# A change to a kernel

A Trainium2 kernel in Tile for eight cores. Each change is traced through the code before it is run; then its result is given, and at the end why.

## The inputs

From the reference program:

~~~python
kernel_name = 'mk_adj_preln_d1_adj_128_a03a24'
_drawn_inputs = setup_float32
def setup_float32(seed: int = 0):
    np.random.seed(seed)
    _w = jnp.asarray
    def _rec_inputs():
        import jax
        import jax.numpy as jnp
        _gk = jax.random.key(0)
        x = -0.000929 + 1 * jax.random.normal(jax.random.fold_in(_gk, 1), (8192, 128), jnp.float32)
        _a = jax.random.bernoulli(jax.random.fold_in(_gk, 2), 0.000976562, (8192, 8192))
        _a = jnp.logical_or(_a, jnp.eye(8192, dtype=bool))
        _af = _a.astype(jnp.float32)
        _af = _af * jax.random.uniform(jax.random.fold_in(_gk, 3), (8192, 8192), jnp.float32, 0.05, 1e+09)
        adj = _af
        return x, adj
    x, adj = _rec_inputs()
    def _L0_gnn_setup():
        import jax, jax.numpy as jnp
        import numpy as np
        N, F_IN, F_OUT, H = (8192, 128, 128, 4)
        NEG = -1000000000.0
        key = jax.random.key(0)
        k1, k2, k3, k4, k5 = jax.random.split(key, 5)
        x = jax.random.normal(k1, (N, F_IN), dtype=jnp.float32)
        edge = jax.random.uniform(k2, (N, N)) < 0.05
        mask = jnp.where(edge, 0.0, NEG).astype(jnp.float32)
        def xavier(k, shape, fan_in, fan_out):
            lim = float(np.sqrt(6.0 / (fan_in + fan_out)))
            return jax.random.uniform(k, shape, minval=-lim, maxval=lim, dtype=jnp.float32)
        W = xavier(k3, (H, F_IN, F_OUT), F_IN, F_OUT)
        a_src = xavier(k4, (H, F_OUT), F_OUT, 1)
        a_tgt = xavier(k5, (H, F_OUT), F_OUT, 1)
        return {'x': x, 'mask': mask, 'W': W, 'a_src': a_src, 'a_tgt': a_tgt}
    _L0_gnn_all = _L0_gnn_setup()
    _L0_gnn_in = {k: v for k, v in _L0_gnn_all.items() if k in ('W', 'a_src', 'a_tgt', )}
    del _L0_gnn_all
    return {
        "x": x,
        "adj": adj,
        "L0_gnn_W": _L0_gnn_in["W"],
        "L0_gnn_a_src": _L0_gnn_in["a_src"],
        "L0_gnn_a_tgt": _L0_gnn_in["a_tgt"],
    }
def setup_float32(seed=0):
    import zlib
    import numpy as np
    out = dict(_drawn_inputs(seed))
    spreads = {}
    factors = {}
    for name, (base, spread) in spreads.items():
        noise = np.random.default_rng([zlib.crc32(name.encode()), seed]).standard_normal(out[name].shape)
        drawn = base * np.exp(spread * noise) if base else spread * noise
        out[name] = jnp.asarray(drawn.astype(out[name].dtype))
    for name, factor in factors.items():
        out[name] = (out[name] * factor).astype(out[name].dtype)
    return out
def setup_inputs():
    return {k: jnp.asarray(v).astype(jnp.bfloat16) for k, v in setup_float32(0).items()}
~~~

## The kernel

This version passes the check below.

~~~python
from contextlib import ExitStack
from concourse import mybir, masks
import concourse.bass as bass
from concourse.kernels.custom_comms.mesh import tile_mesh_allgather_device
dt = mybir.dt
AF = mybir.ActivationFunctionType
ALU = mybir.AluOpType
AX = mybir.AxisListType
GROUPS = [list(range(8))]
NC = 8
RT = 8
H = 4
BW = 112
SW = 64
def input_shard_spec():
    rows = ("core_a", "core_b", "hbm")
    return {"x": (rows, None), "adj": (rows, None)}
def is_v(ps, c, jt, hh):
    return False
def kernel(tc, ins, outs):
    nc = tc.nc
    f32, bf, f16 = dt.float32, dt.bfloat16, dt.float16
    x, adj = ins["x"], ins["adj"]
    Wd, asd, atd = ins["L0_gnn_W"], ins["L0_gnn_a_src"], ins["L0_gnn_a_tgt"]
    out = outs[0]
    with (
        tc.sbuf_pool(name="const", bufs=1) as cp,
        tc.sbuf_pool(name="work", bufs=2) as wp,
        tc.psum_pool(name="xps", bufs=2) as xp,
        tc.psum_pool(name="accps", bufs=1) as accp,
        ExitStack() as stack,
    ):
        prostack = ExitStack()
        pr = prostack.enter_context(tc.sbuf_pool(name="pro", bufs=1))
        xj = pr.tile([128, RT, 128], bf, name="xj")
        xo = cp.tile([128, RT, 128], bf, name="xo")
        wsb = cp.tile([128, H, 128], bf, name="wsb")
        abc = pr.tile([128, 2 * H, 128], bf, name="abc")
        nc.sync.dma_start(out=xj[:], in_=x[:, :].rearrange("(b p) f -> p b f", p=128))
        nc.scalar.dma_start(out=wsb[:], in_=Wd[:, :, :].rearrange("h f o -> f h o"))
        nc.scalar.dma_start(out=abc[:, 0:H, :], in_=asd[:, :].unsqueeze(0).to_broadcast([128, H, 128]))
        nc.scalar.dma_start(out=abc[:, H:2 * H, :], in_=atd[:, :].unsqueeze(0).to_broadcast([128, H, 128]))
        nc.sync.dma_start(out=xo[:], in_=x[:, :].rearrange("(p b) f -> p b f", p=128))
        adjt = [cp.tile([128, 10, 1024], bf, name=f"adj{k}") for k in range(2)]
        def load_adj(g):
            t = adjt[g % 2]
            c = g % NC
            cols = slice(c * 1024, c * 1024 + 1024)
            for hf in range(2):
                r0 = hf * 512
                nc.sync.dma_start(
                    out=t[0:BW, hf * 5:hf * 5 + 4, :],
                    in_=adj[r0:r0 + 448, cols].rearrange("(b p) j -> p b j", p=BW),
                )
                nc.sync.dma_start(out=t[0:SW, hf * 5 + 4, :], in_=adj[r0 + 448:r0 + 512, cols])
            return t
        idf = pr.tile([128, 128], f32, name="idf")
        idb = cp.tile([128, 128], bf, name="idb")
        idh = cp.tile([128, 128], f16, name="idh")
        ones = pr.tile([128, 128], f32, name="ones")
        masks.make_identity(nc, idf[:])
        nc.vector.tensor_copy(out=idb[:], in_=idf[:])
        nc.vector.tensor_copy(out=idh[:], in_=idf[:])
        nc.vector.memset(ones[:], 1.0)
        for k in range(2):
            eng = nc.vector if k == 0 else nc.gpsimd
            eng.memset(adjt[k][SW:128, :, :], 1.0)
        aug = cp.tile([128, H, 2, 512], bf, name="aug")
        nc.gpsimd.memset(aug[:], 0.0)
        nc.gpsimd.tensor_copy(
            out=aug[0:BW, :, :, 0:448].rearrange("p h s (b k) -> p (h s) b k", b=4),
            in_=idb[0:BW, 0:BW].unsqueeze(1).unsqueeze(1).to_broadcast([BW, 2 * H, 4, BW]),
        )
        nc.gpsimd.tensor_copy(
            out=aug[0:SW, :, :, 448:512].rearrange("p h s k -> p (h s) k"),
            in_=idb[0:SW, 0:SW].unsqueeze(1).to_broadcast([SW, 2 * H, SW]),
        )
        payt = cp.tile([128, 576], f32, name="payt")
        pay0 = payt[:, 0:512].bitcast(bf)
        xs = pr.tile([128, RT], f32, name="xs")
        xc = pr.tile([128, RT, 128], f32, name="xc")
        sq = pr.tile([128, RT, 128], f32, name="sq")
        vs = pr.tile([128, RT], f32, name="vs")
        nc.vector.tensor_reduce(out=xs[:], in_=xj[:], op=ALU.add, axis=AX.X)
        nc.vector.tensor_scalar(out=xs[:], in0=xs[:], scalar1=1.0 / 128, scalar2=None, op0=ALU.mult)
        nc.vector.tensor_tensor(out=xc[:], in0=xj[:], in1=xs[:].unsqueeze(2).to_broadcast([128, RT, 128]), op=ALU.subtract)
        nc.vector.tensor_tensor(out=sq[:], in0=xc[:], in1=xc[:], op=ALU.mult)
        nc.vector.tensor_reduce(out=vs[:], in_=sq[:], op=ALU.add, axis=AX.X)
        nc.vector.tensor_scalar(out=vs[:], in0=vs[:], scalar1=1.0 / 128, scalar2=1e-5, op0=ALU.mult, op1=ALU.add)
        nc.scalar.activation(vs[:], vs[:], AF.Sqrt)
        nc.vector.reciprocal(out=vs[:], in_=vs[:])
        for b in range(RT):
            nc.vector.tensor_scalar(out=pay0[:, b * 128:b * 128 + 128], in0=xc[:, b, :], scalar1=vs[:, b:b + 1], scalar2=0.0, op0=ALU.mult, op1=ALU.max)
        prod = pr.tile([128, H, 128], f32, name="prod")
        wst = pr.tile([128, 2 * H], f32, name="wst")
        wstb = pr.tile([128, 2 * H], bf, name="wstb")
        for k in range(2):
            nc.vector.tensor_tensor(out=prod[:], in0=wsb[:], in1=abc[:, k * H:(k + 1) * H, :], op=ALU.mult)
            nc.vector.tensor_reduce(out=wst[:, k * H:(k + 1) * H], in_=prod[:], op=ALU.add, axis=AX.X)
        nc.vector.tensor_copy(out=wstb[:], in_=wst[:])
        wrep = pr.tile([128, H, 128], bf, name="wrep")
        nc.vector.tensor_copy(out=wrep[:], in_=wst[:, 0:H].unsqueeze(2).to_broadcast([128, H, 128]))
        hT = cp.tile([128, 1024], bf, name="hT")
        hTp = xp.tile([128, 1024], bf, name="X")
        for b in range(RT):
            nc.tensor.transpose(hTp[:, b * 128:b * 128 + 128], pay0[:, b * 128:b * 128 + 128], idb[:])
        nc.vector.tensor_copy(out=hT[:], in_=hTp[:])
        stp = xp.tile([128, RT, 2 * H], f32, name="X")
        for b in range(RT):
            nc.tensor.matmul(stp[:, b, :], hT[:, b * 128:b * 128 + 128], wstb[:], start=(b == 0), stop=True, skip_group_check=True)
        nc.vector.tensor_copy(out=payt[:, 512:576], in_=stp[:].rearrange("p b k -> p (b k)"))
        allt = cp.tile([128, NC, 576], f32, name="allt")
        all0 = allt[:, :, 0:512].bitcast(bf)
        tile_mesh_allgather_device(tc, allt[:], payt[:], "R p f -> S p R f", replica_groups=GROUPS)
        s08 = cp.tile([128, H, 1024], f16, name="s08")
        srow = pr.tile([1, H, 2, 512], bf, name="srow")
        for h in range(H):
            sp = xp.tile([128, 1024], f32, name="X")
            for hf in range(2):
                nc.tensor.matmul(sp[:, hf * 512:hf * 512 + 512], wrep[:, h, :], hT[:, hf * 512:hf * 512 + 512])
            nc.scalar.activation(s08[:, h, :], sp[:], AF.Copy, scale=0.8)
            nc.scalar.activation(srow[0:1, h, :, :].rearrange("p s k -> p (s k)"), sp[0:1, :], AF.Copy, scale=0.2)
        nc.scalar.dma_start(out=aug[BW:BW + 1, :, :, 0:448], in_=srow[:, :, :, 0:448])
        nc.scalar.dma_start(out=aug[SW:SW + 1, :, :, 448:512], in_=srow[:, :, :, 448:512])
        NJ = NC * RT
        stall = pr.tile([128, NJ, 2 * H], f32, name="stall")
        nc.vector.tensor_copy(
            out=stall[:].rearrange("p (r b) k -> p r (b k)", r=NC),
            in_=allt[:, :, 512:576],
        )
        smx = pr.tile([128, H], f32, name="smx")
        nc.vector.tensor_reduce(out=smx[:], in_=stall[:, :, 0:H].rearrange("p j k -> p k j"), op=ALU.max, axis=AX.X)
        smp = xp.tile([H, 128], f32, name="X")
        nc.tensor.transpose(smp[:], smx[:], idf[:])
        sm1 = pr.tile([H, 1], f32, name="sm1")
        nc.vector.tensor_reduce(out=sm1[:], in_=smp[:], op=ALU.max, axis=AX.X)
        sm2 = pr.tile([H, 128], f32, name="sm2")
        nc.vector.tensor_scalar(out=sm2[:], in0=ones[0:H, :], scalar1=sm1[:, 0:1], scalar2=None, op0=ALU.mult)
        smb = xp.tile([128, H], f32, name="X")
        nc.tensor.matmul(smb[:], sm2[:], idf[0:H, 0:H])
        smaxb = pr.tile([128, H], f32, name="smaxb")
        nc.vector.tensor_copy(out=smaxb[:], in_=smb[:])
        tcol = stall[:, :, H:2 * H]
        nthr = cp.tile([128, NJ, H], f32, name="nthr")
        nc.vector.tensor_scalar(out=nthr[:], in0=tcol, scalar1=-0.8, scalar2=None, op0=ALU.mult)
        zt = pr.tile([128, NJ, H], f32, name="zt")
        base = cp.tile([128, NJ, H], f32, name="base")
        nc.vector.tensor_tensor(out=zt[:], in0=tcol, in1=smaxb[:].unsqueeze(1).to_broadcast([128, NJ, H]), op=ALU.add)
        nc.vector.scalar_tensor_tensor(out=zt[:], in0=zt[:], scalar=0.2, in1=zt[:], op0=ALU.mult, op1=ALU.max)
        nc.vector.tensor_tensor(out=base[:], in0=tcol, in1=zt[:], op=ALU.subtract)
        prostack.close()
        wtp = stack.enter_context(tc.sbuf_pool(name="wts", bufs=17, reuse_waits="tile"))
        amax = cp.tile([128, NJ], f32, name="amax")
        bias = cp.tile([128, NJ, H], f32, name="bias")
        lsum = cp.tile([128, 2, NJ, 2], f32, name="lsum")
        racc = cp.tile([128, 1024], f32, name="racc")
        def col_max(g, t):
            c = g % NC
            t1 = wp.tile([128, 4, 1024], bf, name="t1", bufs=1)
            nc.vector.tensor_tensor(out=t1[0:BW], in0=t[0:BW, 0:4, :], in1=t[0:BW, 5:9, :], op=ALU.max)
            nc.vector.tensor_tensor(out=t1[0:BW, 0:2, :], in0=t1[0:BW, 0:2, :], in1=t1[0:BW, 2:4, :], op=ALU.max)
            nc.vector.tensor_tensor(out=t1[0:BW, 0, :], in0=t1[0:BW, 0, :], in1=t1[0:BW, 1, :], op=ALU.max)
            for k in (4, 9):
                nc.vector.tensor_tensor(out=t1[0:SW, 0, :], in0=t1[0:SW, 0, :], in1=t[0:SW, k, :], op=ALU.max)
            tp = xp.tile([128, RT, BW], bf, name="X")
            for b in range(RT):
                nc.tensor.transpose(tp[:, b, :], t1[0:BW, 0, b * 128:b * 128 + 128], idb[0:BW, 0:BW])
            js = slice(c * RT, c * RT + RT)
            nc.vector.tensor_reduce(out=amax[:, js], in_=tp[:], op=ALU.max, axis=AX.X)
            nc.vector.tensor_tensor(out=bias[:, js, :], in0=base[:, js, :], in1=amax[:, js].unsqueeze(2).to_broadcast([128, RT, H]), op=ALU.subtract)
        def tiles(ps, c, jt, t):
            j = c * RT + jt
            w = wtp.tile([128, 2, 1024], bf, name="w")
            for hh in range(2):
                h = 2 * ps + hh
                X = xp.tile([128, 1024], f32, name="X")
                v = is_v(ps, c, jt, hh)
                if not v:
                    y = wp.tile([128, 1024], f16, name="y", bufs=3)
                    nc.vector.tensor_scalar(out=y[:], in0=s08[:, h, :], scalar1=nthr[:, j, h:h + 1], scalar2=None, op0=ALU.max)
                    for hf in range(2):
                        nc.tensor.matmul(X[:, hf * 512:hf * 512 + 512], idh[:], y[:, hf * 512:hf * 512 + 512], start=True, stop=True, skip_group_check=True)
                for hf in range(2):
                    for b in range(5):
                        k, n = (BW + 1, BW) if b < 4 else (SW + 1, SW)
                        o = hf * 512 + b * BW
                        nc.tensor.matmul(
                            X[:, o:o + n], t[0:k, hf * 5 + b, jt * 128:jt * 128 + 128], aug[0:k, h, hf, b * BW:b * BW + n],
                            start=(v and b == 0), stop=True, skip_group_check=True,
                        )
                src = X
                if v:
                    src = wp.tile([128, 1024], f32, name="xv", bufs=2)
                    nc.vector.scalar_tensor_tensor(out=src[:], in0=s08[:, h, :], scalar=nthr[:, j, h:h + 1], in1=X[:], op0=ALU.max, op1=ALU.add)
                nc.scalar.activation(w[:, hh, :], src[:], AF.Exp, bias=bias[:, j, h:h + 1], accum_out=lsum[:, ps, j, hh:hh + 1])
            return w
        def exchange(ps, c):
            js = slice(c * RT, c * RT + RT)
            pay = wp.tile([128, RT, 2, 2], f32, name="pay")
            nc.vector.tensor_copy(out=pay[:, :, :, 0], in_=amax[:, js].unsqueeze(2).to_broadcast([128, RT, 2]))
            nc.vector.tensor_copy(out=pay[:, :, :, 1], in_=lsum[:, ps, js, :])
            ev = wp.tile([128, NC, RT * 4], f32, name="ev")
            tile_mesh_allgather_device(tc, ev[:], pay[:].rearrange("p a b k -> p (a b k)"), "R p f -> S p R f", replica_groups=GROUPS)
            e4 = ev[:].rearrange("p r (q k) -> p r q k", k=2)
            Q = 2 * RT
            mx = wp.tile([128, Q], f32, name="mx")
            nc.vector.tensor_reduce(out=mx[:], in_=e4[:, :, :, 0].rearrange("p r q -> p q r"), op=ALU.max, axis=AX.X)
            d = wp.tile([128, NC + 1, Q], f32, name="d")
            nc.vector.tensor_tensor(out=d[:, 0:NC, :], in0=e4[:, :, :, 0], in1=mx[:].unsqueeze(1).to_broadcast([128, NC, Q]), op=ALU.subtract)
            nc.vector.tensor_tensor(out=d[:, NC, :], in0=pay[:].rearrange("p a b k -> p (a b) k")[:, :, 0], in1=mx[:], op=ALU.subtract)
            nc.scalar.activation(d[:], d[:], AF.Exp)
            el = wp.tile([128, NC, Q], f32, name="el")
            nc.vector.tensor_tensor(out=el[:], in0=d[:, 0:NC, :], in1=e4[:, :, :, 1], op=ALU.mult)
            lg = wp.tile([128, Q], f32, name="lg")
            nc.vector.tensor_reduce(out=lg[:], in_=el[:].rearrange("p r q -> p q r"), op=ALU.add, axis=AX.X)
            nc.vector.reciprocal(out=lg[:], in_=lg[:])
            cc = wp.tile([128, RT, 2], f32, name="cc")
            nc.vector.tensor_tensor(out=cc[:].rearrange("p a b -> p (a b)"), in0=lg[:], in1=d[:, NC, :], op=ALU.mult)
            hc = wp.tile([128, RT, 2, 128], bf, name="hc")
            for jt in range(RT):
                for hh in range(2):
                    nc.vector.tensor_scalar(out=hc[:, jt, hh, :], in0=all0[:, c, jt * 128:jt * 128 + 128], scalar1=cc[:, jt, hh:hh + 1], scalar2=None, op0=ALU.mult)
            return hc
        acc = {}
        def main(g, jt, hc, w):
            ps, c = divmod(g, NC)
            if ps not in acc:
                acc[ps] = accp.tile([128, 2, 1024], f32, name="acc")
            for hh in range(2):
                for hf in range(2):
                    nc.tensor.matmul(
                        acc[ps][:, hh, hf * 512:hf * 512 + 512], hc[:, jt, hh, :], w[:, hh, hf * 512:hf * 512 + 512],
                        start=(c == 0 and jt == 0), stop=(c == NC - 1 and jt == RT - 1),
                    )
        def finish(ps):
            for hh in range(2):
                h = 2 * ps + hh
                z = wp.tile([128, 1024], bf, name="z")
                nc.vector.tensor_copy(out=z[:], in_=acc[ps][:, hh, :])
                v = xp.tile([128, RT, 128], f32, name="X")
                for b in range(RT):
                    zb = z[:].rearrange("f (p b) -> f b p", b=RT)
                    hb = hT[:].rearrange("f (p b) -> f b p", b=RT)
                    nc.tensor.matmul(v[:, b, :], zb[:, b, :], wsb[:, h, :], start=(b % 4 == 0), stop=False, skip_group_check=True)
                    nc.tensor.matmul(v[:, b, :], hb[:, b, :], idb[:], start=False, stop=True, skip_group_check=True)
                vf = v[:].rearrange("p b o -> p (b o)")
                mn = wp.tile([128, 1024], f32, name="mn", bufs=1)
                nc.vector.tensor_scalar(out=mn[:], in0=vf, scalar1=0.0, scalar2=None, op0=ALU.min)
                nc.scalar.activation(mn[:], mn[:], AF.Exp)
                if h == 0:
                    nc.vector.scalar_tensor_tensor(out=racc[:], in0=vf, scalar=0.0, in1=mn[:], op0=ALU.max, op1=ALU.add)
                else:
                    nc.vector.scalar_tensor_tensor(out=mn[:], in0=vf, scalar=0.0, in1=mn[:], op0=ALU.max, op1=ALU.add)
                    nc.vector.tensor_tensor(out=racc[:], in0=racc[:], in1=mn[:], op=ALU.add)
        G = 2 * NC
        prev = None
        for g in range(G):
            ps, c = divmod(g, NC)
            t = load_adj(g)
            if ps == 0:
                col_max(g, t)
            ws = []
            for jt in range(RT):
                if prev is not None:
                    main(g - 1, jt, prev[0], prev[1][jt])
                ws.append(tiles(ps, c, jt, t))
            hc = exchange(ps, c)
            if g == NC:
                finish(0)
            prev = (hc, ws)
        for jt in range(RT):
            main(G - 1, jt, prev[0], prev[1][jt])
        finish(1)
        stack.close()
        fp = stack.enter_context(tc.sbuf_pool(name="finp", bufs=1, reuse_waits="tile"))
        res = cp.tile([128, 1024], bf, name="res")
        nc.vector.tensor_scalar(out=racc[:], in0=racc[:], scalar1=0.25, scalar2=-1.0, op0=ALU.mult, op1=ALU.add)
        nc.vector.tensor_tensor(out=res[:], in0=racc[:], in1=xo[:].rearrange("p b f -> p (b f)"), op=ALU.add)
        fin = fp.tile([128, NC, 1024], bf, name="fin")
        tile_mesh_allgather_device(tc, fin[:], res[:], "R p f -> S p R f", replica_groups=GROUPS)
        nc.sync.dma_start(out=out[:, :].rearrange("(r p b) f -> p r (b f)", r=NC, p=128), in_=fin[:])
~~~

## The check

Each version is built for the chip and then run in the instruction-level simulator with its race detector on. The run must end, and the outputs must be finite and agree with the reference within bounds. A version can fail by a data race, a semaphore race, a deadlock, NaN or inf, wrong values, a read of memory that it has not written, or a refusal by the build. The simulator fills memory that was never written with NaN and refuses most reads of bytes that still belong to an earlier tile. Tile gives a tile its slot at its first write; tiles of one tag take their slots in the order in which the code first writes them, while other ready work may be reordered; a deadlock over slots is found when the kernel is built.

## Change 1, to the kernel above

~~~diff
--- before.py
+++ after.py
@@ -15,8 +15,11 @@
 def input_shard_spec():
     rows = ("core_a", "core_b", "hbm")
     return {"x": (rows, None), "adj": (rows, None)}
-def is_v(ps, c, jt, hh):
-    return False
+SIZES0 = (8,) * 8
+SIZES1 = (8,) * 7 + (4, 2, 2)
+LAG = 2
+def is_v(ps, j, hh):
+    return ((2 * j + hh) * 3) % 10 >= 3
 def kernel(tc, ins, outs):
     nc = tc.nc
     f32, bf, f16 = dt.float32, dt.bfloat16, dt.float16
@@ -62,9 +65,12 @@
         nc.vector.tensor_copy(out=idb[:], in_=idf[:])
         nc.vector.tensor_copy(out=idh[:], in_=idf[:])
         nc.vector.memset(ones[:], 1.0)
+        onesb = pr.tile([1, 1024], bf, name="onesb")
+        nc.vector.memset(onesb[:], 1.0)
         for k in range(2):
-            eng = nc.vector if k == 0 else nc.gpsimd
-            eng.memset(adjt[k][SW:128, :, :], 1.0)
+            nc.scalar.dma_start(out=adjt[k][BW:BW + 1, :, :], in_=onesb[:].unsqueeze(1).to_broadcast([1, 10, 1024]))
+            for q in (4, 9):
+                nc.scalar.dma_start(out=adjt[k][SW:SW + 1, q, :], in_=onesb[:])
         aug = cp.tile([128, H, 2, 512], bf, name="aug")
         nc.gpsimd.memset(aug[:], 0.0)
         nc.gpsimd.tensor_copy(
@@ -75,22 +81,25 @@
             out=aug[0:SW, :, :, 448:512].rearrange("p h s k -> p (h s) k"),
             in_=idb[0:SW, 0:SW].unsqueeze(1).to_broadcast([SW, 2 * H, SW]),
         )
-        payt = cp.tile([128, 576], f32, name="payt")
-        pay0 = payt[:, 0:512].bitcast(bf)
-        xs = pr.tile([128, RT], f32, name="xs")
-        xc = pr.tile([128, RT, 128], f32, name="xc")
-        sq = pr.tile([128, RT, 128], f32, name="sq")
-        vs = pr.tile([128, RT], f32, name="vs")
-        nc.vector.tensor_reduce(out=xs[:], in_=xj[:], op=ALU.add, axis=AX.X)
-        nc.vector.tensor_scalar(out=xs[:], in0=xs[:], scalar1=1.0 / 128, scalar2=None, op0=ALU.mult)
-        nc.vector.tensor_tensor(out=xc[:], in0=xj[:], in1=xs[:].unsqueeze(2).to_broadcast([128, RT, 128]), op=ALU.subtract)
-        nc.vector.tensor_tensor(out=sq[:], in0=xc[:], in1=xc[:], op=ALU.mult)
-        nc.vector.tensor_reduce(out=vs[:], in_=sq[:], op=ALU.add, axis=AX.X)
-        nc.vector.tensor_scalar(out=vs[:], in0=vs[:], scalar1=1.0 / 128, scalar2=1e-5, op0=ALU.mult, op1=ALU.add)
-        nc.scalar.activation(vs[:], vs[:], AF.Sqrt)
-        nc.vector.reciprocal(out=vs[:], in_=vs[:])
-        for b in range(RT):
-            nc.vector.tensor_scalar(out=pay0[:, b * 128:b * 128 + 128], in0=xc[:, b, :], scalar1=vs[:, b:b + 1], scalar2=0.0, op0=ALU.mult, op1=ALU.max)
+        hpay = cp.tile([128, 1024], bf, name="hpay")
+        stpay = cp.tile([128, 64], f32, name="stpay")
+        pay0 = hpay[:]
+        bst = pr.tile([128, RT, 6], f32, name="bst")
+        mv = pr.tile([128, RT, 2], f32, name="mv")
+        rstd = pr.tile([128, RT], f32, name="rstd")
+        hn = pr.tile([128, RT, 128], bf, name="hn")
+        for b in range(RT):
+            nc.vector.bn_stats(out=bst[:, b, :], in_=xj[:, b, :])
+        for b in range(RT):
+            nc.vector.bn_aggr(out=mv[:, b, :], in_=bst[:, b, :])
+        nc.vector.tensor_scalar(out=rstd[:], in0=mv[:, :, 1], scalar1=1e-5, scalar2=None, op0=ALU.add)
+        nc.scalar.activation(rstd[:], rstd[:], AF.Sqrt)
+        nc.vector.reciprocal(out=rstd[:], in_=rstd[:])
+        warm = pr.tile([128, 1], f32, name="warm")
+        nc.scalar.activation(warm[:], rstd[:, 0:1], AF.Exp, scale=0.0)
+        for b in range(RT):
+            nc.vector.tensor_scalar(out=hn[:, b, :], in0=xj[:, b, :], scalar1=mv[:, b, 0:1], scalar2=rstd[:, b:b + 1], op0=ALU.subtract, op1=ALU.mult)
+        nc.vector.tensor_scalar(out=pay0, in0=hn[:].rearrange("p b f -> p (b f)"), scalar1=0.0, scalar2=None, op0=ALU.max)
         prod = pr.tile([128, H, 128], f32, name="prod")
         wst = pr.tile([128, 2 * H], f32, name="wst")
         wstb = pr.tile([128, 2 * H], bf, name="wstb")
@@ -98,7 +107,7 @@
             nc.vector.tensor_tensor(out=prod[:], in0=wsb[:], in1=abc[:, k * H:(k + 1) * H, :], op=ALU.mult)
             nc.vector.tensor_reduce(out=wst[:, k * H:(k + 1) * H], in_=prod[:], op=ALU.add, axis=AX.X)
         nc.vector.tensor_copy(out=wstb[:], in_=wst[:])
-        wrep = pr.tile([128, H, 128], bf, name="wrep")
+        wrep = cp.tile([128, H, 128], bf, name="wrep")
         nc.vector.tensor_copy(out=wrep[:], in_=wst[:, 0:H].unsqueeze(2).to_broadcast([128, H, 128]))
         hT = cp.tile([128, 1024], bf, name="hT")
         hTp = xp.tile([128, 1024], bf, name="X")
@@ -108,51 +117,43 @@
         stp = xp.tile([128, RT, 2 * H], f32, name="X")
         for b in range(RT):
             nc.tensor.matmul(stp[:, b, :], hT[:, b * 128:b * 128 + 128], wstb[:], start=(b == 0), stop=True, skip_group_check=True)
-        nc.vector.tensor_copy(out=payt[:, 512:576], in_=stp[:].rearrange("p b k -> p (b k)"))
-        allt = cp.tile([128, NC, 576], f32, name="allt")
-        all0 = allt[:, :, 0:512].bitcast(bf)
-        tile_mesh_allgather_device(tc, allt[:], payt[:], "R p f -> S p R f", replica_groups=GROUPS)
+        nc.vector.tensor_copy(out=stpay[:], in_=stp[:].rearrange("p b k -> p (b k)"))
+        all0 = cp.tile([128, NC, 1024], bf, name="all0")
+        allst = cp.tile([128, NC, 64], f32, name="allst")
+        tile_mesh_allgather_device(tc, allst[:], stpay[:], "R p f -> S p R f", replica_groups=GROUPS, stream="st")
+        tile_mesh_allgather_device(tc, all0[:], hpay[:], "R p f -> S p R f", replica_groups=GROUPS, stream="h")
         s08 = cp.tile([128, H, 1024], f16, name="s08")
-        srow = pr.tile([1, H, 2, 512], bf, name="srow")
-        for h in range(H):
-            sp = xp.tile([128, 1024], f32, name="X")
-            for hf in range(2):
-                nc.tensor.matmul(sp[:, hf * 512:hf * 512 + 512], wrep[:, h, :], hT[:, hf * 512:hf * 512 + 512])
-            nc.scalar.activation(s08[:, h, :], sp[:], AF.Copy, scale=0.8)
-            nc.scalar.activation(srow[0:1, h, :, :].rearrange("p s k -> p (s k)"), sp[0:1, :], AF.Copy, scale=0.2)
-        nc.scalar.dma_start(out=aug[BW:BW + 1, :, :, 0:448], in_=srow[:, :, :, 0:448])
-        nc.scalar.dma_start(out=aug[SW:SW + 1, :, :, 448:512], in_=srow[:, :, :, 448:512])
+        smx = cp.tile([128, H], f32, name="smx")
+        srow = cp.tile([1, 2, 2, 512], bf, name="srow")
+        def score_rows(ps):
+            for h in (2 * ps, 2 * ps + 1):
+                sp = xp.tile([128, 1024], f32, name="X")
+                for hf in range(2):
+                    nc.tensor.matmul(sp[:, hf * 512:hf * 512 + 512], wrep[:, h, :], hT[:, hf * 512:hf * 512 + 512])
+                nc.scalar.activation(s08[:, h, :], sp[:], AF.Copy, scale=0.8)
+                nc.vector.tensor_scalar(out=srow[0:1, h % 2, :, :].rearrange("p s k -> p (s k)"), in0=sp[0:1, :], scalar1=0.2, scalar2=None, op0=ALU.mult)
+                nc.vector.tensor_reduce(out=smx[:, h:h + 1], in_=sp[:], op=ALU.max, axis=AX.X)
+            hs = slice(2 * ps, 2 * ps + 2)
+            nc.scalar.dma_start(out=aug[BW:BW + 1, hs, :, 0:448], in_=srow[:, :, :, 0:448])
+            nc.scalar.dma_start(out=aug[SW:SW + 1, hs, :, 448:512], in_=srow[:, :, :, 448:512])
+        score_rows(0)
         NJ = NC * RT
-        stall = pr.tile([128, NJ, 2 * H], f32, name="stall")
-        nc.vector.tensor_copy(
-            out=stall[:].rearrange("p (r b) k -> p r (b k)", r=NC),
-            in_=allt[:, :, 512:576],
-        )
-        smx = pr.tile([128, H], f32, name="smx")
-        nc.vector.tensor_reduce(out=smx[:], in_=stall[:, :, 0:H].rearrange("p j k -> p k j"), op=ALU.max, axis=AX.X)
-        smp = xp.tile([H, 128], f32, name="X")
-        nc.tensor.transpose(smp[:], smx[:], idf[:])
-        sm1 = pr.tile([H, 1], f32, name="sm1")
-        nc.vector.tensor_reduce(out=sm1[:], in_=smp[:], op=ALU.max, axis=AX.X)
-        sm2 = pr.tile([H, 128], f32, name="sm2")
-        nc.vector.tensor_scalar(out=sm2[:], in0=ones[0:H, :], scalar1=sm1[:, 0:1], scalar2=None, op0=ALU.mult)
-        smb = xp.tile([128, H], f32, name="X")
-        nc.tensor.matmul(smb[:], sm2[:], idf[0:H, 0:H])
-        smaxb = pr.tile([128, H], f32, name="smaxb")
-        nc.vector.tensor_copy(out=smaxb[:], in_=smb[:])
-        tcol = stall[:, :, H:2 * H]
         nthr = cp.tile([128, NJ, H], f32, name="nthr")
-        nc.vector.tensor_scalar(out=nthr[:], in0=tcol, scalar1=-0.8, scalar2=None, op0=ALU.mult)
-        zt = pr.tile([128, NJ, H], f32, name="zt")
         base = cp.tile([128, NJ, H], f32, name="base")
-        nc.vector.tensor_tensor(out=zt[:], in0=tcol, in1=smaxb[:].unsqueeze(1).to_broadcast([128, NJ, H]), op=ALU.add)
-        nc.vector.scalar_tensor_tensor(out=zt[:], in0=zt[:], scalar=0.2, in1=zt[:], op0=ALU.mult, op1=ALU.max)
-        nc.vector.tensor_tensor(out=base[:], in0=tcol, in1=zt[:], op=ALU.subtract)
+        def thresholds(c0, c1, ps):
+            n = (c1 - c0) * RT
+            js = slice(c0 * RT, c1 * RT)
+            hs = slice(2 * ps, 2 * ps + 2)
+            tcol = allst[:, c0:c1, :].rearrange("p r (b k) -> p (r b) k", k=2 * H)[:, :, H + 2 * ps:H + 2 * ps + 2]
+            zt = wp.tile([128, NJ, 2], f32, name="zt", bufs=1)
+            nc.vector.tensor_scalar(out=nthr[:, js, hs], in0=tcol, scalar1=-0.8, scalar2=None, op0=ALU.mult)
+            nc.vector.tensor_tensor(out=zt[:, 0:n, :], in0=tcol, in1=smx[:, hs].unsqueeze(1).to_broadcast([128, n, 2]), op=ALU.add)
+            nc.vector.scalar_tensor_tensor(out=zt[:, 0:n, :], in0=zt[:, 0:n, :], scalar=0.2, in1=zt[:, 0:n, :], op0=ALU.mult, op1=ALU.max)
+            nc.vector.tensor_tensor(out=base[:, js, hs], in0=tcol, in1=zt[:, 0:n, :], op=ALU.subtract)
+        thresholds(0, 1, 0)
         prostack.close()
         wtp = stack.enter_context(tc.sbuf_pool(name="wts", bufs=17, reuse_waits="tile"))
         amax = cp.tile([128, NJ], f32, name="amax")
-        bias = cp.tile([128, NJ, H], f32, name="bias")
-        lsum = cp.tile([128, 2, NJ, 2], f32, name="lsum")
         racc = cp.tile([128, 1024], f32, name="racc")
         def col_max(g, t):
             c = g % NC
@@ -167,17 +168,23 @@
                 nc.tensor.transpose(tp[:, b, :], t1[0:BW, 0, b * 128:b * 128 + 128], idb[0:BW, 0:BW])
             js = slice(c * RT, c * RT + RT)
             nc.vector.tensor_reduce(out=amax[:, js], in_=tp[:], op=ALU.max, axis=AX.X)
-            nc.vector.tensor_tensor(out=bias[:, js, :], in0=base[:, js, :], in1=amax[:, js].unsqueeze(2).to_broadcast([128, RT, H]), op=ALU.subtract)
-        def tiles(ps, c, jt, t):
-            j = c * RT + jt
+        def open_group(ps, j0, n):
+            js, hs = slice(j0, j0 + n), slice(2 * ps, 2 * ps + 2)
+            bias = wp.tile([128, RT, 2], f32, name="bias")
+            pay = wp.tile([128, 2, RT, 2], f32, name="pay")
+            nc.vector.tensor_tensor(out=bias[:, 0:n, :], in0=base[:, js, hs], in1=amax[:, js].unsqueeze(2).to_broadcast([128, n, 2]), op=ALU.subtract)
+            nc.vector.tensor_scalar(out=pay[:, 0, 0:n, :], in0=bias[:, 0:n, :], scalar1=-1.0, scalar2=None, op0=ALU.mult)
+            return bias, pay
+        def tiles(ps, j, t, q, bias, pay):
+            jt = j % RT
             w = wtp.tile([128, 2, 1024], bf, name="w")
             for hh in range(2):
                 h = 2 * ps + hh
                 X = xp.tile([128, 1024], f32, name="X")
-                v = is_v(ps, c, jt, hh)
+                v = is_v(ps, j, hh)
                 if not v:
                     y = wp.tile([128, 1024], f16, name="y", bufs=3)
-                    nc.vector.tensor_scalar(out=y[:], in0=s08[:, h, :], scalar1=nthr[:, j, h:h + 1], scalar2=None, op0=ALU.max)
+                    nc.gpsimd.tensor_scalar(out=y[:], in0=s08[:, h, :], scalar1=60000.0, scalar2=nthr[:, j, h:h + 1], op0=ALU.min, op1=ALU.max)
                     for hf in range(2):
                         nc.tensor.matmul(X[:, hf * 512:hf * 512 + 512], idh[:], y[:, hf * 512:hf * 512 + 512], start=True, stop=True, skip_group_check=True)
                 for hf in range(2):
@@ -192,56 +199,59 @@
                 if v:
                     src = wp.tile([128, 1024], f32, name="xv", bufs=2)
                     nc.vector.scalar_tensor_tensor(out=src[:], in0=s08[:, h, :], scalar=nthr[:, j, h:h + 1], in1=X[:], op0=ALU.max, op1=ALU.add)
-                nc.scalar.activation(w[:, hh, :], src[:], AF.Exp, bias=bias[:, j, h:h + 1], accum_out=lsum[:, ps, j, hh:hh + 1])
+                nc.scalar.activation(w[:, hh, :], src[:], AF.Exp, bias=bias[:, q, hh:hh + 1], accum_out=pay[:, 1, q, hh:hh + 1])
             return w
-        def exchange(ps, c):
-            js = slice(c * RT, c * RT + RT)
-            pay = wp.tile([128, RT, 2, 2], f32, name="pay")
-            nc.vector.tensor_copy(out=pay[:, :, :, 0], in_=amax[:, js].unsqueeze(2).to_broadcast([128, RT, 2]))
-            nc.vector.tensor_copy(out=pay[:, :, :, 1], in_=lsum[:, ps, js, :])
-            ev = wp.tile([128, NC, RT * 4], f32, name="ev")
-            tile_mesh_allgather_device(tc, ev[:], pay[:].rearrange("p a b k -> p (a b k)"), "R p f -> S p R f", replica_groups=GROUPS)
-            e4 = ev[:].rearrange("p r (q k) -> p r q k", k=2)
-            Q = 2 * RT
-            mx = wp.tile([128, Q], f32, name="mx")
-            nc.vector.tensor_reduce(out=mx[:], in_=e4[:, :, :, 0].rearrange("p r q -> p q r"), op=ALU.max, axis=AX.X)
-            d = wp.tile([128, NC + 1, Q], f32, name="d")
-            nc.vector.tensor_tensor(out=d[:, 0:NC, :], in0=e4[:, :, :, 0], in1=mx[:].unsqueeze(1).to_broadcast([128, NC, Q]), op=ALU.subtract)
-            nc.vector.tensor_tensor(out=d[:, NC, :], in0=pay[:].rearrange("p a b k -> p (a b) k")[:, :, 0], in1=mx[:], op=ALU.subtract)
-            nc.scalar.activation(d[:], d[:], AF.Exp)
-            el = wp.tile([128, NC, Q], f32, name="el")
-            nc.vector.tensor_tensor(out=el[:], in0=d[:, 0:NC, :], in1=e4[:, :, :, 1], op=ALU.mult)
-            lg = wp.tile([128, Q], f32, name="lg")
-            nc.vector.tensor_reduce(out=lg[:], in_=el[:].rearrange("p r q -> p q r"), op=ALU.add, axis=AX.X)
-            nc.vector.reciprocal(out=lg[:], in_=lg[:])
-            cc = wp.tile([128, RT, 2], f32, name="cc")
-            nc.vector.tensor_tensor(out=cc[:].rearrange("p a b -> p (a b)"), in0=lg[:], in1=d[:, NC, :], op=ALU.mult)
+        def send(n, pay):
+            ev = wp.tile([128, NC, 2, RT * 2], f32, name="ev")
+            tile_mesh_allgather_device(
+                tc, ev[:].rearrange("p r k q -> p r (k q)"), pay[:].rearrange("p k a b -> p (k a b)"),
+                "R p f -> S p R f", replica_groups=GROUPS, stream="l",
+            )
+            return ev
+        def receive(j0, n, pay, ev):
+            Q = 2 * n
+            mx = wp.tile([128, 2 * RT], f32, name="mx")
+            d = wp.tile([128, NC + 1, 2 * RT], f32, name="d")
+            el = wp.tile([128, NC, 2 * RT], f32, name="el")
+            lg = wp.tile([128, 2 * RT], f32, name="lg")
+            cc = wp.tile([128, 2 * RT], f32, name="cc")
             hc = wp.tile([128, RT, 2, 128], bf, name="hc")
-            for jt in range(RT):
+            nc.vector.tensor_reduce(out=mx[:, 0:Q], in_=ev[:, :, 0, 0:Q].rearrange("p r q -> p q r"), op=ALU.max, axis=AX.X)
+            nc.vector.tensor_tensor(out=d[:, 0:NC, 0:Q], in0=ev[:, :, 0, 0:Q], in1=mx[:, 0:Q].unsqueeze(1).to_broadcast([128, NC, Q]), op=ALU.subtract)
+            nc.vector.tensor_tensor(out=d[:, NC, 0:Q], in0=pay[:, 0, :, :].rearrange("p a b -> p (a b)")[:, 0:Q], in1=mx[:, 0:Q], op=ALU.subtract)
+            nc.scalar.activation(d[:, :, 0:Q], d[:, :, 0:Q], AF.Exp)
+            nc.vector.tensor_tensor(out=el[:, :, 0:Q], in0=d[:, 0:NC, 0:Q], in1=ev[:, :, 1, 0:Q], op=ALU.mult)
+            nc.vector.tensor_reduce(out=lg[:, 0:Q], in_=el[:, :, 0:Q].rearrange("p r q -> p q r"), op=ALU.add, axis=AX.X)
+            nc.vector.reciprocal(out=lg[:, 0:Q], in_=lg[:, 0:Q])
+            nc.vector.tensor_tensor(out=cc[:, 0:Q], in0=lg[:, 0:Q], in1=d[:, NC, 0:Q], op=ALU.mult)
+            for q in range(n):
+                c, jt = divmod(j0 + q, RT)
                 for hh in range(2):
-                    nc.vector.tensor_scalar(out=hc[:, jt, hh, :], in0=all0[:, c, jt * 128:jt * 128 + 128], scalar1=cc[:, jt, hh:hh + 1], scalar2=None, op0=ALU.mult)
+                    nc.gpsimd.tensor_scalar(
+                        out=hc[:, q, hh, :], in0=all0[:, c, jt * 128:jt * 128 + 128],
+                        scalar1=cc[:, 2 * q + hh:2 * q + hh + 1], scalar2=1.0, op0=ALU.mult, op1=ALU.mult,
+                    )
             return hc
         acc = {}
-        def main(g, jt, hc, w):
-            ps, c = divmod(g, NC)
+        def main(ps, j, hcq, w):
             if ps not in acc:
                 acc[ps] = accp.tile([128, 2, 1024], f32, name="acc")
             for hh in range(2):
                 for hf in range(2):
                     nc.tensor.matmul(
-                        acc[ps][:, hh, hf * 512:hf * 512 + 512], hc[:, jt, hh, :], w[:, hh, hf * 512:hf * 512 + 512],
-                        start=(c == 0 and jt == 0), stop=(c == NC - 1 and jt == RT - 1),
+                        acc[ps][:, hh, hf * 512:hf * 512 + 512], hcq[:, hh, :], w[:, hh, hf * 512:hf * 512 + 512],
+                        start=(j == 0), stop=(j == NJ - 1),
                     )
         def finish(ps):
             for hh in range(2):
                 h = 2 * ps + hh
-                z = wp.tile([128, 1024], bf, name="z")
+                z = wp.tile([128, 1024], bf, name="z", bufs=1)
                 nc.vector.tensor_copy(out=z[:], in_=acc[ps][:, hh, :])
                 v = xp.tile([128, RT, 128], f32, name="X")
                 for b in range(RT):
                     zb = z[:].rearrange("f (p b) -> f b p", b=RT)
                     hb = hT[:].rearrange("f (p b) -> f b p", b=RT)
-                    nc.tensor.matmul(v[:, b, :], zb[:, b, :], wsb[:, h, :], start=(b % 4 == 0), stop=False, skip_group_check=True)
+                    nc.tensor.matmul(v[:, b, :], zb[:, b, :], wsb[:, h, :], start=(b % 4 == 0), stop=True, skip_group_check=True)
                     nc.tensor.matmul(v[:, b, :], hb[:, b, :], idb[:], start=False, stop=True, skip_group_check=True)
                 vf = v[:].rearrange("p b o -> p (b o)")
                 mn = wp.tile([128, 1024], f32, name="mn", bufs=1)
@@ -252,24 +262,48 @@
                 else:
                     nc.vector.scalar_tensor_tensor(out=mn[:], in0=vf, scalar=0.0, in1=mn[:], op0=ALU.max, op1=ALU.add)
                     nc.vector.tensor_tensor(out=racc[:], in0=racc[:], in1=mn[:], op=ALU.add)
-        G = 2 * NC
-        prev = None
-        for g in range(G):
-            ps, c = divmod(g, NC)
-            t = load_adj(g)
-            if ps == 0:
-                col_max(g, t)
+        groups = []
+        for ps in range(2):
+            j0 = 0
+            for n in (SIZES0 if ps == 0 else SIZES1):
+                groups.append((ps, j0, n))
+                j0 += n
+        at = {0: load_adj(0), 1: load_adj(1)}
+        col_max(0, at[0])
+        todo = []
+        pend = None
+        first = True
+        for gi, (ps, j0, n) in enumerate(groups):
+            bias, pay = open_group(ps, j0, n)
             ws = []
-            for jt in range(RT):
-                if prev is not None:
-                    main(g - 1, jt, prev[0], prev[1][jt])
-                ws.append(tiles(ps, c, jt, t))
-            hc = exchange(ps, c)
-            if g == NC:
+            for q in range(n):
+                j = j0 + q
+                g = ps * NC + j // RT
+                if pend is not None and q == min(LAG, n - 1):
+                    pp, pj, pn, ppay, pev, pws = pend
+                    hc = receive(pj, pn, ppay, pev)
+                    todo += [(pp, pj + k, hc[:, k], pws[k]) for k in range(pn)]
+                    pend = None
+                rest = n - q
+                for _ in range(-(-len(todo) // rest) if q >= min(LAG, n - 1) else 0):
+                    main(*todo.pop(0))
+                ws.append(tiles(ps, j, at[g], q, bias, pay))
+                if j % RT == RT - 1 and g + 2 < 2 * NC:
+                    at[g + 2] = load_adj(g + 2)
+                if j % RT == 3 and ps == 0 and g + 1 < NC:
+                    if first:
+                        thresholds(1, NC, 0)
+                        score_rows(1)
+                        thresholds(0, NC, 1)
+                        first = False
+                    col_max(g + 1, at[g + 1])
+            if ps == 1 and j0 == 0:
                 finish(0)
-            prev = (hc, ws)
-        for jt in range(RT):
-            main(G - 1, jt, prev[0], prev[1][jt])
+            pend = (ps, j0, n, pay, send(n, pay), ws)
+        pp, pj, pn, ppay, pev, pws = pend
+        hc = receive(pj, pn, ppay, pev)
+        for k in range(pn):
+            main(pp, pj + k, hc[:, k], pws[k])
         finish(1)
         stack.close()
         fp = stack.enter_context(tc.sbuf_pool(name="finp", bufs=1, reuse_waits="tile"))
~~~

### Trace

1. The diff in order:
 - `is_v` now depends on `j` and sends most tiles down the `xv` path. `SIZES0`, `SIZES1` and `LAG` are new.
 - The `adjt` memsets become scalar-queue DMAs of `onesb` into rows 112 and 64.
 - LayerNorm moves to `bn_stats`/`bn_aggr`. `payt`/`allt` split into `hpay`/`stpay` and `all0`/`allst`, with streams "h" and "st".
 - `wrep`, `srow` and `smx` move to `cp`. `score_rows` and `thresholds` run in parts.
 - `open_group` makes rotating `bias` and `pay`. `tiles` writes sums into `pay`. `y` and `hc` move to gpsimd.
 - `exchange` splits into `send` and `receive`. The main loop handles groups of 8, 4 and 2. `z` drops to one buffer.

2. The ones rows. Matmuls read `t[0:k, hf * 5 + b, ...]` with k=113 for b<4 and k=65 for b=4. `load_adj` writes rows 0..111 of blocks 0-3 and 5-8, and rows 0..63 of blocks 4 and 9. Row 112 of all ten blocks, and row 64 of blocks 4 and 9, come from the new DMAs. Does anything read rows 65..111 of block 4? `col_max` takes `t[0:SW, k, :]`, so no. Every row read has a writer.

3. Accumulation on the `v` path. For j=0, hh=1: (1*3)%10=3, so v is true and no `y` matmul runs. `start=(v and b == 0)` fires once in each half, and each half is one 512-column fp32 bank. The Trainium skill's PSUM page says such a first matmul clears the bits of the whole bank, so blocks b=1..4 overwrite their own columns 112..511. The five widths 4*112+64 cover all 512. The vector op then has one PSUM input, `X`, and one SBUF input, which is legal.

4. Gpsimd operands. `y` reads `s08` and `nthr`; `hc` reads `all0` and `cc`. All are in SBUF, so the engine's lack of PSUM access does not matter. The added `min` with 60000.0 does not touch scores of this size.

5. Local maximum instead of global. `sp` repeats the score row on all partitions, so `smx[:, h:h + 1]` is the core's own maximum. Does the cross-core normalisation still hold? `pay[:, 0]` is `-bias`, the shift actually used by the exponent. `receive` multiplies by exp(own shift minus group maximum) and divides by the summed terms, so differing shifts cancel. Rounding near 1e9 is shared by `bias` and `pay`, which keeps them consistent.

6. Order of thresholds. `thresholds(0, 1, 0)` fills j=0..7, heads 0-1. At j=3, `thresholds(1, NC, 0)`, `score_rows(1)` and `thresholds(0, NC, 1)` fill the rest, before j=8 reads them. `amax` for column group g+1 is written at j%8==3 of group g, before `open_group` reads it. `at[g + 2]` loads after the last tile of g into the same `adjt`, which Tile orders. `wrep` is now in `cp`, so its late read after `prostack.close()` is safe.

7. Slots. With n=8, at q=2 there are 8 items in `todo` and rest=6, so 2 are issued, then 2, 1, 1, 1, 1. At most 16 `w` tiles are live against 17. `pay` and `bias` have two slots, as given. For n=4 at q=2, 4 and 4 are issued; for n=2 at q=1, everything is. `acc[0]` is read by `finish(0)` after group 8, and `acc[1]` first appears in group 9. `X` takes four banks and `acc` four. No cycle appears.

8. Space, in bytes per partition. Const:
 - `adjt` 40960, `all0` 16384, `aug` 8192, `s08` 8192, `srow` 4096, `racc` 4096
 - `xo`, `hT`, `hpay`, `allst` and `res` 2048 each, 10240 together
 - `wsb`, `wrep`, `nthr` and `base` 4096 together
 - `idb`, `idh`, `stpay` and `amax` 1024 together, `smx` 32 padded

 This is 97312.
 Work: `t1` 8192, `y` 6144, `xv` 8192, `hc` 8192, `mn` 4096, `z` 2048, `ev` 2048, `d` 1152, `el` 1024, `zt` 512, and `bias`, `pay`, `mx`, `lg`, `cc` 768. This is 42368.
 `wts` is 17*4096=69632. The total is 209312 against about 212,800 (about 208 KiB usable), so it fits by about 3.4 KiB on the printed tiles.

9. Partial groups in `send`. The group list has eight groups of 8, then seven of 8, then 4, 2, 2. `pay = wp.tile([128, 2, RT, 2], f32, name="pay")` always holds 32 elements per partition.
 - The writers are `pay[:, 0, 0:n, :]` in `open_group` and `pay[:, 1, q, hh:hh + 1]` for q<n in `tiles`.
 - At n=8 that is 16+16=32 elements, complete.
 - At n=4 (group index 15, j0=56) it is 8+8=16. `pay[:, 0, 4:8, :]` and `pay[:, 1, 4:8, :]` have no writer in this tile.

10. Does the gather read only the written part? `send(n, pay)` receives `n` but passes `pay[:].rearrange("p k a b -> p (k a b)")`, all 32 elements. So the gather's source includes the 16 unwritten ones. Their slot belonged to the `pay` of group 13, two allocations earlier in the two-slot tag, so the bytes still belong to an earlier tile. `receive` later slices `0:Q`, so the stale values never reach arithmetic, but the read at the source has already happened. Groups 16 and 17 (n=2) repeat it with 24 unwritten elements. This follows from shapes alone, on any schedule.

11. Remaining places. `finish` with `stop=True` changes no clearing flag. `srow` is rewritten for `score_rows(1)` after its DMAs, which Tile orders. The stream handling inside `tile_mesh_allgather_device` is not printed, so its semaphores are left undecided.

12. Weighing. Values, slots and space hold on the printed lines. The certain fault is the whole-tile send of a partly written `pay` at the group of four, late in the second pass, where bytes of an earlier tile are read. The forecast is a refused read there, after fifteen sound groups, with the unseen stream semaphores only a lesser possibility.

Verdict before the run: it reads memory that it has not written, or goes out of bounds (chance of passing: 8 in 100).

### Result

The version read memory that it had not written, or went out of bounds.

~~~text
concourse.bass_interp.WorkerFailure: Worker process crashed during simulation: 6 (exit code 1), 8 (exit code 1)
Worker 6 raised RuntimeError: Attempt to read data for sbuf tensor pay_5182 (id: 544) accessed memory that's potentially conflicting with
- pay_4548 (line 174, id: 478)
(The other workers' errors are in this exception's `raised`, and on stderr.)
~~~

## Trying a fix

Step 10 found it: `pay_5182` is likely the tile of the group of four, `pay_4548` the tile two groups earlier in its slot. The gather in `send` reads all 32 elements, 16 unwritten. Partial groups need the tile filled before their own writes, keeping one payload shape.

~~~diff
--- before.py
+++ after.py
@@ -173,4 +173,6 @@
             bias = wp.tile([128, RT, 2], f32, name="bias")
             pay = wp.tile([128, 2, RT, 2], f32, name="pay")
+            if n < RT:
+                nc.vector.memset(pay[:], 0.0)
             nc.vector.tensor_tensor(out=bias[:, 0:n, :], in0=base[:, js, hs], in1=amax[:, js].unsqueeze(2).to_broadcast([128, n, 2]), op=ALU.subtract)
             nc.vector.tensor_scalar(out=pay[:, 0, 0:n, :], in0=bias[:, 0:n, :], scalar1=-1.0, scalar2=None, op0=ALU.mult)
~~~

The memset writes all 32 elements of `pay` in the groups of 4, 2 and 2, so the gather finds no foreign bytes; `receive` slices to `0:Q`, so the zeros reach no arithmetic. No tile or space is added, and Tile orders the overlapping writes. Group 13's tile is already consumed in group 14. What remains is a fault hidden in the last three groups or in the final values. Chance of passing: 85 in 100.

The patched version passed the check.

The run confirms that the unwritten part of `pay` was the fault: with it filled, the three short groups, the last exchanges and the outputs pass. It was not run on a chip. The memset cures the read; the gather still carries 16 or 24 unused elements per partition, now zeros, and each short group's writes to `pay` wait for it. The change is kept whole, and the printed lines show no second place to mend.

## Why change 1 failed

The deciding rule comes from the check: the simulator refuses most reads of bytes that still belong to an earlier tile, even if the values are never used. Before the change the lines were safe because `exchange` always handled eight tiles and its two copies filled all of `pay`.

On a chip the stale elements would only be copied into `ev` columns that `receive` never uses, since it slices `0:Q`; by the code only the checker objects.

The trace in hindsight. The forecast was right; steps 9 and 10 decided it, from shapes alone. The failing run alone leaves the gather's stream semaphores open, as step 11 said, and those lines are not printed; the patched version passed with the same streams, so they were not the fault. Step 8's total was not contradicted, since the build went through to simulation.

To carry over. When groups of varying size replace a fixed one, compare the elements written into each payload tile at the smallest size with the elements the send reads from it.
